# A change to a kernel

A Trainium2 kernel in raw Bass. Each change is traced through the code before it is run; then its result is given, and at the end why.

## The inputs

From the reference program:

~~~python
kernel_name = 'mk_decoder_preln_d2_seqx_r8_204d01'
~~~

The reference program's inputs, by name, type and shape:

~~~text
x: float32 [16, 128, 256]
ctx_2048: float32 [16, 128, 256]
L0_attn_Wq: float32 [256, 2048]
L0_attn_bq: float32 [2048]
L0_attn_Wk: float32 [256, 512]
L0_attn_bk: float32 [512]
L0_attn_Wv: float32 [256, 512]
L0_attn_bv: float32 [512]
L0_attn_Wo: float32 [2048, 256]
L0_attn_bo: float32 [256]
L0_attn_sinks: float32 [32]
L0_xattn_q_w: float32 [256, 256]
L0_xattn_q_b: float32 [256]
L0_xattn_k_w: float32 [256, 256]
L0_xattn_k_b: float32 [256]
L0_xattn_v_w: float32 [256, 256]
L0_xattn_v_b: float32 [256]
L0_xattn_k_img_w: float32 [256, 256]
L0_xattn_k_img_b: float32 [256]
L0_xattn_v_img_w: float32 [256, 256]
L0_xattn_v_img_b: float32 [256]
L0_xattn_o_w: float32 [256, 256]
L0_xattn_o_b: float32 [256]
L0_xattn_norm_q_w: float32 [256]
L0_xattn_norm_k_w: float32 [256]
L0_xattn_norm_k_img_w: float32 [256]
L0_ffn_router_weight: float32 [64, 256]
L0_ffn_router_bias: float32 [64]
L0_ffn_expert_bias: float32 [64, 256]
L1_attn_Wq: float32 [256, 256]
L1_attn_Wk: float32 [64, 256]
L1_attn_Wv: float32 [64, 256]
L1_attn_memory: float32 [64, 64]
L1_attn_memory_norm: float32 [64, 1]
L1_attn_memory_weight: float32 [1]
L1_xattn_Wh: float32 [2, 128, 128]
L1_xattn_wg_w: float32 [256, 256]
L1_xattn_wo_w: float32 [256, 256]
L1_xattn_gn_gamma: float32 [256]
L1_xattn_gn_beta: float32 [256]
L1_ffn_gate_weight: float32 [8, 256]
L1_ffn_gate_up_proj: float32 [8, 1024, 256]
L1_ffn_down_proj: float32 [8, 256, 512]
~~~

## The kernel

This version passes the check below. Parts that the changes do not touch are left out, as marked.

~~~python
from contextlib import ExitStack
import numpy as np
import concourse.bass as bass
from concourse import mybir
F32 = mybir.dt.float32
H16 = mybir.dt.float16
BF16 = mybir.dt.bfloat16
I32 = mybir.dt.int32
ALU = mybir.AluOpType
ACT = mybir.ActivationFunctionType
AX = mybir.AxisListType
NSEQ, T, DM = 16, 128, 256
P = 128
KT_ = DM // P
NH0, NKV, D0, G0, WIN = 32, 8, 64, 4, 32
NBLK = T // WIN
SCALE0 = float(D0) ** -0.5
MASKED = -1.0e30
NHX, DHX = 16, 16
NHM, DHM, NQM = 8, 8, 4
E0, TOP0 = 64, 8
NE, NI = 8, 512
# ... lines 23 to 28 stand in the diff
    "product": ["keys0", "kv0", "q0a", "q0b", "s0p0", "s0p1", "pv0", "wo0", "qkv1", "s1p0", "s1p1", "pv1",
                "wo1", "rl", "rwT", "eb", "qkv3", "mem", "s3ap0", "s3ap1", "pv3a", "s3bp0", "s3bp1", "pv3b",
                "mixqkv", "mixs"],
# ... lines 32 to 46 left out
def at(name, it, u):
    _, k, uses = MEMBER.get(name, (name, 0, 1))
    return it * uses + (k + 1)
TURNS = NSEQ // 2
# ... lines 51 to 76 left out
def all_turns(eng, own, order, stages, turn):
# ... lines 78 to 83 left out
    with eng.Fori(0, TURNS - 1) as it:
        own.enter(it)
# ... lines 86 to 88 left out
        own.leave(TURNS - 1)
# ... lines 90 to 93 left out
def program(nc, a, out):
    with ExitStack() as ctx:
        def sb(name, shape, dt=F32):
            return ctx.enter_context(nc.sbuf_tensor(name, shape, dt))
# ... lines 98 to 100 left out
        def sig(name, u=""):
            name = f"{MEMBER.get(name, (name,))[0]}{u}"
            if name not in sigs:
                sigs[name] = sem("s_" + name)
            return sigs[name]
        def two(name, shape, dt=F32):
            return [sb(f"{name}{u}", shape, dt) for u in range(2)]
        PS = [ctx.enter_context(nc.psum_tensor(f"ps{u}", [P, 4, 512], F32)) for u in range(2)]
        ident = sb("ident", [P, P])
        identb, identm = sb("identb", [P, P], H16), sb("identm", [P, P], BF16)
        eps = sb("eps", [P, 4])
        minus_half = eps[:, 3:4]
        decay = sb("decay", [P, 2, T])
        iota8 = sb("iota8", [P, NE])
        rows = sb("rows", [P, 9, DM])
        BO, QB, KB, VB, OB, NQ, NK_, GAM, BET = range(9)
        mem = sb("mem", [P, 65])
        memw = sb("memw", [P, 4])
# ... lines 119 to 125 stand in the diff
        xr, xn = two("xr", [P, DM]), two("xn", [P, DM])
        bst, mv, rstd = two("bst", [P, 6]), two("mv", [P, 2]), two("rstd", [P, 6])
        xT, cT = two("xT", [P, KT_, T]), two("cT", [P, KT_, T])
        big = two("big", [P, 2048])
        kf = two("kf", [P, 2, 512])
        ptf = two("ptf", [P, 2048])
        pt_h = [b[:, 0:1024].bitcast(H16) for b in ptf]
        pt_l = [b[:, 1024:2048].bitcast(H16) for b in ptf]
        st32 = two("st32", [P, 4, 32])
        qf = [b[:, 0:DM] for b in big]
        kvf = [b[:, DM:3 * DM].rearrange("p (a d) -> p a d", a=2) for b in big]
        af2 = [b[:, 3 * DM:4 * DM] for b in big]
        af = two("af", [P, DM])
# ... lines 139 to 145 stand in the diff
            def two_a(name, shape, dt=F32):
                return [sb_a(f"{name}{u}", shape, dt) for u in range(2)]
            b0, spread = sb_a("b0", [64, 1152], H16), sb_a("spread", [64, 1152], H16)
            wq_h, wq_l = sb_a("wq_h", [P, KT_, 2048], H16), sb_a("wq_l", [P, KT_, 2048], H16)
            wk_h, wk_l = sb_a("wk_h", [P, KT_, 512], H16), sb_a("wk_l", [P, KT_, 512], H16)
            wv_h, wv_l = sb_a("wv_h", [P, KT_, 512], H16), sb_a("wv_l", [P, KT_, 512], H16)
# ... lines 152 to 160 left out
            xT_h, xT_l = two_a("xT_h", [P, KT_, 160], H16), two_a("xT_l", [P, KT_, 160], H16)
            qhl = two_a("qhl", [P, 2048])
            q_h = [b[:, 0:1024].bitcast(H16) for b in qhl]
            q_l = [b[:, 1024:2048].bitcast(H16) for b in qhl]
            k_h, k_l = two_a("k_h", [P, 4, 160], H16), two_a("k_l", [P, 4, 160], H16)
            v_h, v_l = two_a("v_h", [P, 1024], H16), two_a("v_l", [P, 1024], H16)
            qp, kp = v_h, v_l
            vp1 = [two_a(f"vp1{p}", [P, NHX, DHX + 1], H16) for p in "hl"]
            vp3 = [two_a(f"vp3{p}", [P, NHM, DHM + 1], H16) for p in "hl"]
            lg, wt = two_a("lg", [P, 2, E0]), two_a("wt", [P, T])
            sinkT = sb_a("sinkT", [P, 32])
        experts = sb("experts", [P, NE, 2 * 2048 + 2 * 1024], H16)
        GU_H, GU_L, DN_H, DN_L = [slice(a, b) for a, b in ((0, 2048), (2048, 4096), (4096, 5120), (5120, 6144))]
        chosen4, rest4 = sb("chosen4", [P, 2, 4, NE]), sb("rest4", [P, 4, NE])
        lg4, where4 = sb("lg4", [P, 4, NE]), sb("where4", [P, 4, NE])
        tops = sb("tops", [P, 3, NSEQ])
        chosen = sb("chosen", [P, 5, NE], H16)
        ranks, filled = sb("ranks", [P, 4, NE]), sb("filled", [P, NE])
        slot_f, slots = sb("slot_f", [P, 2, NSEQ]), sb("slots", [P, 2, NSEQ], I32)
        table_f = sb("table_f", [P, 4, NE])
# ... lines 181 to 187 stand in the diff
            return PS[u][:, b, :].bitcast(H16)
        ps_all = [PS[u][:, :, :].rearrange("p b n -> p (b n)") for u in range(2)]
        def q_table(t, n):
            return t[:, None, :].to_broadcast([P, n, 512])
        def k_table(t, n):
            v = t[:]
            return bass.AP(v.tensor, v.offset, [v.ap[0], [0, n], [G0 * WIN, NBLK], [1, WIN]])
# ... lines 195 to 202 left out
        class Own:
# ... lines 204 to 208 left out
            def mark(self, ins):
                ins.then_inc(self.sem, 1)
                self.n += 1
            def wait(self):
                self.eng.wait_ge(self.sem, self.value())
            def link(self, ins):
                self.mark(ins)
                self.wait()
            def enter(self, it):
                self.base, self.n, self.it = self.base + self.n, 0, it
            def leave(self, turns):
# ... lines 220 to 226 stand in the diff
        BTURNS = NSEQ // 4
        def four(bufs, lo, w):
            return [x[:] for x in bufs] + [x[:, lo:lo + w] for x in ptf]
        xr_b, xn_b, af_b = four(xr, 0, DM), four(xn, 256, DM), four(af, 512, DM)
# ... lines 231 to 247 stand in the diff
            return PS[0][:, 2 * (n % 2), :]
        def ps_up(n):
            return PS[0][:, 2 * (n % 2) + 1, :]
        def ps_xT():
            return PS[1][:, 0, 0:DM]
        def ps_y():
            return PS[1][:, 1, 0:DM]
        def ps_hT(n):
            return PS[1][:, 2 + n % 2, :]
        def tensor_b(pe, mm, mm3):
            def ranked(it):
                pe.wait_ge(sig("b_chosen"), it + 1)
                pe.matmul(ps_b(0, 1, 5 * NE, 256), tri[:, 0:P], chosen[:].rearrange("p b e -> p (b e)"),
                          start=True, stop=False, skip_group_check=True)
                for i in range(4):
                    m = pe.matmul(ps_b(0, 1, (4 - i) * NE, 256 + (i + 1) * NE).rearrange("p (b e) -> p b e", e=NE),
                                  tri[:, P:2 * P], chosen[:, i:i + 1, :].to_broadcast([P, 4 - i, NE]),
                                  start=False, stop=False, skip_group_check=True)
                m.then_inc(sig("b_ranks"), 1)
            for it in range(BTURNS):
                def W(name, u):
                    pe.wait_ge(sig(name, u), at(name, it, u))
# ... lines 270 to 274 left out
                def b1(u):
                    W("b_xT", u)
                    pe.wait_ge(sig("mixT"), 1)
                    for h in range(2):
                        mm(ps_b(u, 0, P, h * P), mixT[:, h, :], vall[:, 4 * it + u, h, :], True, True)
# ... lines 280 to 305 left out
            def turned_rows(j):
                pe.wait_ge(sig(f"row_in{j % 6}"), 16 * (j // 6 + 1))
                if j >= 1:
                    pe.wait_ge(sig("c_xl"), j)
                else:
                    for u in range(4):
                        pe.wait_ge(sig("b_xT5", u), BTURNS)
                for k in range(KT_):
                    m = pe.transpose(ps_xT()[:, k * P:(k + 1) * P], row_in[j % 6][:, k * P:(k + 1) * P], ident[:])
                m.then_inc(sig("c_xT"), 1)
            expert = {}
            def hidden(j):
# ... lines 318 to 323 left out
                for k in range(KT_):
                    xh, xl = [x[j % 2][:, k * P:(k + 1) * P] for x in (xTh, xTl)]
                    for g, o in ((0, ps_gate(j)), (1, ps_up(j))):
                        c = k * 1024 + g * NI
                        wh_, wl_ = [experts[:, bass.ds(e, 1), w.start + c:w.start + c + NI].rearrange("p o n -> p (o n)")
# ... lines 329 to 339 left out
            def down(j):
                pe.wait_ge(sig("c_hh"), j + 1)
                pe.wait_ge(sig("c_hl"), j + 1)
                if j >= 1:
                    pe.wait_ge(sig("c_yo"), j)
                e = expert[j]
                for i in range(4):
                    hh, hl = [h[j % 2][:, i * P:(i + 1) * P] for h in (hTh, hTl)]
                    dh, dl = [experts[:, bass.ds(e, 1), w.start + i * DM:w.start + (i + 1) * DM]
                              .rearrange("p o n -> p (o n)") for w in (DN_H, DN_L)]
                    m = mm3(ps_y(), hh, hl, dh, dl, i == 0, i == 3)
# ... lines 351 to 355 left out
            for n in range(NB + 2):
                if n < NB:
                    expert[n] = pe.value_load(blocks[0:1, 1, n:n + 1], min_val=0, max_val=NE - 1)
                if n + 1 < NB:
                    turned_rows(n + 1)
                if n < NB:
                    hidden(n)
                if 1 <= n <= NB:
                    turned_hidden(n - 1)
# ... lines 365 to 370 stand in the diff
                    f(to[u], ps_b(u, 1, DM), ACT.Copy).then_inc(sig(done, u), 1)
                def w_high(p):
                    act.wait_ge(sig(f"w{p}_in"), 32 * (it + 1))
                    f(experts[:, 2 * it + p, GU_H], stage_gu[p], ACT.Copy)
# ... lines 375 to 388 stand in the diff
                    act.wait_ge(sig("c_gu"), j - 1)
                f(xTh[j % 2], ps_xT(), ACT.Copy).then_inc(sig("c_xh"), 1)
# ... lines 391 to 395 left out
            def hidden_high(j):
                act.wait_ge(sig("c_hT"), j + 1)
                if j >= 2:
                    act.wait_ge(sig("c_y"), j - 1)
                f(hTh[j % 2], ps_hT(j), ACT.Copy).then_inc(sig("c_hh"), 1)
# ... lines 401 to 408 stand in the diff
                    rows_high(n + 1)
                if n < NB:
                    silu(n)
                if 1 <= n <= NB:
# ... lines 413 to 415 left out
        def vector_b(dve, own):
            tt, ts, cp, red = dve.tensor_tensor, dve.tensor_scalar, dve.tensor_copy, dve.tensor_reduce
# ... lines 418 to 424 stand in the diff
            own = Own(dve, "dve_own_b")
            link, mark = own.link, own.mark
            mark(dve.memset(chosen[:], 0.0))
            link(ts(filled[:], iota8[:], float(REGION), None, ALU.mult))
            xs = xall[:].rearrange("p (i u) d -> p i u d", u=4)
            iota = iota8[:, None, :].to_broadcast([P, 4, NE])
            def wide(v):
                return v[:, :, None].to_broadcast([P, 4, NE])
            def first_largest(of, value, place, picked):
                link(red(value, of, AX.X, ALU.max))
                link(tt(where4[:], of, wide(value), ALU.is_equal))
                link(stt(where4[:], where4[:], -float(NE), iota, ALU.mult, ALU.add))
                link(red(place, where4[:], AX.X, ALU.min))
                link(ts(place, place, float(NE), None, ALU.add))
                link(tt(picked, iota, wide(place), ALU.is_equal))
            def chosen_of(it):
                best, best2, place = [tops[:, n, 4 * it:4 * it + 4] for n in range(3)]
                first_largest(lg4[:], best, place, chosen4[:, 0])
# ... lines 443 to 449 stand in the diff
                        filled[:, None, :].to_broadcast([P, 4, NE]), ALU.add))
                link(tt(filled[:], filled[:], total[:, 4 * NE:5 * NE], ALU.add))
                link(tt(chosen4[:], chosen4[:], ranks[:, None, :, :].to_broadcast([P, 2, 4, NE]), ALU.mult))
                link(red(slot_f[:, :, 4 * it:4 * it + 4], chosen4[:], AX.X, ALU.add))
                cp(slots[:, :, 4 * it:4 * it + 4], slot_f[:, :, 4 * it:4 * it + 4]).then_inc(sig("b_slots"), 1)
            for it in range(BTURNS):
                def W(name, u):
                    dve.wait_ge(sig(name, u), at(name, it, u))
# ... lines 458 to 463 left out
                def norm(u, n, x, to):
                    W(f"b_rstd{n}", u)
                    return ts(to[u], x, mv_b[u][:, 0:1], rstd_b[u][:, 0:1], ALU.subtract, ALU.mult)
# ... lines 467 to 473 left out
                def b2n(u):
                    link(stt(xn_b[u], ps_b(u, 0, DM), mv_b[u][:, 0:1], rows[:, GAM, :], ALU.subtract, ALU.mult))
                    W("b_rstdg", u)
                    link(stt(xn_b[u], xn_b[u], rstd_b[u][:, 0:1], rows[:, BET, :], ALU.mult, ALU.add))
                    S(u, stt(af_b[u], ps_b(u, 0, DM, DM), 0.0, xn_b[u], ALU.max, ALU.mult), "b_a")
# ... lines 479 to 481 left out
                    stats(u, "5", xs[:, it, u, :])
                def b4n(u):
# ... lines 484 to 489 stand in the diff
                def w_low(p, part):
                    e = experts[:, 2 * it + p, :]
                    if part == 0:
                        dve.wait_ge(sig(f"w{p}_hi"), it + 1)
                        tt(e[:, GU_L], stage_gu[p], e[:, GU_H], ALU.subtract)
                    else:
                        tt(e[:, DN_L], stage_dn[p], e[:, DN_H], ALU.subtract).then_inc(sig(f"w{p}_lo"), 1)
# ... lines 497 to 510 left out
                w_low(0, 1)
                each(b2n)
                w_low(1, 0)
# ... lines 514 to 519 stand in the diff
            slots_of(BTURNS - 1)
            limits, number = route[:, 0:16], route[:, 16:16 + NB]
            before = route[:, 16 + NB:].rearrange("p (e f) -> p e f", f=NE)
            many, upto = [table_f[:, n, :] for n in range(2)]
            rows16 = row_out[0][:, 0:16 * NE].rearrange("p (e k) -> p e k", e=NE)
            sums8 = row_out[0][:, 0:NE * NE].rearrange("p (e f) -> p e f", e=NE)
            done8 = vall[:].rearrange("p b h e -> p (b h e)")[:, 0:NB * NE].rearrange("p (j e) -> p j e", e=NE)
            held8 = vall[:].rearrange("p b h e -> p (b h e)")[:, 512:512 + NB * NE].rearrange("p (j e) -> p j e", e=NE)
            link(stt(table_f[:, 2, :], iota8[:], -float(REGION), filled[:], ALU.mult, ALU.add))
            link(tt(rows16, table_f[:, 2, :][:, :, None].to_broadcast([P, NE, 16]),
                    limits[:, None, :].to_broadcast([P, NE, 16]), ALU.is_gt))
            link(red(many, rows16, AX.X, ALU.add))
            link(tt(sums8, many[:, None, :].to_broadcast([P, NE, NE]), before, ALU.mult))
            link(red(upto, sums8, AX.X, ALU.add))
            link(tt(done8, upto[:, None, :].to_broadcast([P, NB, NE]), number[:, :, None].to_broadcast([P, NB, NE]), ALU.is_le))
            link(red(block_f[:, 1, :], done8, AX.X, ALU.add))
            link(tt(held8, done8, many[:, None, :].to_broadcast([P, NB, NE]), ALU.mult))
            link(red(block_f[:, 0, :], held8, AX.X, ALU.add))
            link(tt(block_f[:, 0, :], number, block_f[:, 0, :], ALU.subtract))
            link(stt(block_f[:, 0, :], block_f[:, 1, :], float(REGION // P), block_f[:, 0, :], ALU.mult, ALU.add))
# ... lines 540 to 550 stand in the diff
                    dve.wait_ge(sig("c_gu"), j - 1)
                tt(xTl[j % 2], ps_xT(), xTh[j % 2], ALU.subtract).then_inc(sig("c_xl"), 1)
            def product(j):
# ... lines 554 to 556 left out
                tt(prod[j % 2], sil[j % 2], ps_up(j), ALU.mult).then_inc(sig("c_prod"), 1)
            def hidden_low(j):
# ... lines 559 to 561 left out
                tt(hTl[j % 2], ps_hT(j), hTh[j % 2], ALU.subtract).then_inc(sig("c_hl"), 1)
            rows_low(0)
            for n in range(NB + 2):
                if n + 1 < NB:
                    rows_low(n + 1)
                if n < NB:
# ... lines 568 to 593 stand in the diff
                    pool.wait_ge(sig(f"b_var{n}", u), at(f"b_var{n}", it, u))
                    y = rstd_b[u][:, 0:1]
                    own.link(pool.tensor_tensor(y, mv_b[u][:, 1:2], eps[:, e:e + 1], ALU.add))
# ... lines 597 to 600 left out
                    rs(u, "g", 2)
                if it > 0:
                    send(it - 1)
# ... lines 604 to 620 stand in the diff
                sp.wait_ge(sig("mixqkv_out", u), at("mixqkv_out", TURNS - 1, u))
            for it in range(BTURNS):
                for p in range(2):
# ... lines 624 to 651 stand in the diff
            def load(dst, src, name="consts"):
                sp.dma_start(dst, src).then_inc(sig(name), 16)
            for u in range(2):
                sp.dma_start(xin[u][:], A["x"][u]).then_inc(sig(f"x_in{u}"), 16)
                sp.dma_start(cin[u][:], A["ctx"][u]).then_inc(sig(f"x_in{u}"), 16)
# ... lines 657 to 659 left out
            load(kf[1][:], A["wv"], "w_in")
            load(ptf[0][0:64, 0:1152], A["b0"], "w_in")
            load(ptf[1][0:64, 0:1152], A["spread"], "w_in")
# ... lines 663 to 669 stand in the diff
            load(mem[64:128, :], A["mem"])
            for i in range(9):
                load(rows[:, i, :], A["rows"][i:i + 1, :].to_broadcast([P, DM]))
            load(xn[0][:], A["mask"])
# ... lines 674 to 682 stand in the diff
            cs = A["ctx"].rearrange("(i u) p d -> i u p d", u=2)
            with sp.Fori(0, NSEQ // 2 - 1) as it:
                for u in range(2):
                    sp.wait_ge(sig("ln0", u), at("ln0", it, u))
                    sp.wait_ge(sig("tr0", u), at("tr0", it, u))
                    nx = bass.ds(it + 1, 1)
                    sp.dma_start(xin[u][:], xs[nx, u].rearrange("o p d -> (o p) d")).then_inc(sig(f"x_in{u}"), 16)
                    sp.dma_start(cin[u][:], cs[nx, u].rearrange("o p d -> (o p) d")).then_inc(sig(f"x_in{u}"), 16)
            sync_b(sp)
        @block.tensor
        def _(pe):
# ... lines 694 to 705 left out
            pe.wait_ge(sig("consts"), 16 * n_consts)
            pe.wait_ge(sig("w_ready"), 3)
            turn = [None, None]
            def W(name, u):
                pe.wait_ge(sig(name, u), at(name, turn[u], u))
# ... lines 711 to 919 left out
        def _(act):
            own = Own(act, "act_own", PER["act"])
# ... lines 922 to 927 left out
            f(wv_h[:], kf[1][:], ACT.Copy).then_inc(sig("w_high"), 1)
            act.wait_ge(sig("consts"), 16 * n_consts)
# ... lines 930 to 932 left out
            f(identb[:], ident[:], ACT.Copy).then_inc(sig("w_ready"), 1)
            f(memw[:, 1:2], memw[:, 0:1], ACT.Exp, scale=-1.0).then_inc(sig("memw"), 1)
            act.preload_act_table_set("exp_and_others")
            turn = [None, None]
            def W(name, u):
                act.wait_ge(sig(name, u), at(name, turn[u], u))
# ... lines 939 to 944 left out
            def v0h(u):
                W("kv0", u)
                f(v_h[u][:], ps_all[u][:, 1024:2048], ACT.Copy).then_inc(sig("v0h", u), 1)
# ... lines 948 to 951 left out
            def q_high(u, h):
                W(f"q0r{h}", u)
                d, b = [x.rearrange("p (a h m) -> p a h m", a=2, h=2)[:, :, h, :] for x in (q_h[u], big[u][:])]
                f(d, b, ACT.Copy).then_inc(sig(f"q0h{h}", u), 1)
# ... lines 956 to 967 left out
            def turned_high(u, n, h):
                W(f"pT{n}{h}", u)
                c = slice(1024 * h, 1024 * h + 1024)
                f(pt_h[u][:, c], ps_all[u][:, c], ACT.Copy).then_inc(sig(f"pt{n}h{h}", u), 1)
# ... lines 972 to 976 left out
            def rms(u, n, src, y):
                W(f"{n}f", u)
                o = (3 if n == "q1" else 4) * DM
                f(big[u][:, o:o + DM], src, ACT.Square, scale=float(DM) ** -0.5, accum_out=y[:, 1:2]).then_inc(sig(f"{n}ms", u), 1)
            def qkT(u, tr, nm, nk):
                W(tr, u)
                f((pt_h if nk == 8 else qp)[u][:, 0:1024], psb(u, 0), ACT.Copy).then_inc(sig(nm, u), 1)
            def a15(u):
                W("rlm", u)
                f(lg[u][:, 0, :], lg[u][:, 0, :], ACT.Exp, accum_out=sm[u][:, 8:9]).then_inc(sig("rle", u), 1)
            def a19(u):
                W("sgm", u)
                f(af2[u], af2[u], ACT.Tanh, scale=0.5).then_inc(sig("sge", u), 1)
            def a31(u):
                W("mixqkv", u)
                f(big[u][:, 0:512], ps_f(u, 0), ACT.Copy).then_inc(sig("mixqkv_out", u), 1)
# ... lines 993 to 1011 left out
            all_turns(act, own, SCALAR_TURN, stages, turn)
            scalar_b(act, f)
        @block.gpsimd
        def _(pool):
# ... lines 1016 to 1022 stand in the diff
            for i, e in enumerate((EPS_LN, EPS_RMS, EPS_GN, -0.5)):
                own.mark(pool.memset(eps[:, i:i + 1], e))
            own.wait()
            def W(name, u):
                pool.wait_ge(sig(name, u), at(name, turn[u], u))
# ... lines 1028 to 1039 left out
            all_turns(pool, own, POOL_TURN, stages, turn)
            pool_b(pool)
        @block.vector
        def _(dve):
            own = Own(dve, "dve_own", PER["dve"])
            link, mark = own.link, own.mark
            tt, ts, cp, red = dve.tensor_tensor, dve.tensor_scalar, dve.tensor_copy, dve.tensor_reduce
            stt = dve.scalar_tensor_tensor
            mark(dve.memset(acc[:], 0.0))
            for u in range(2):
                for v in (vp1, vp3):
                    mark(dve.memset(v[0][u][:], 1.0))
                    mark(dve.memset(v[1][u][:], 0.0))
            dve.wait_ge(sig("w_high"), 1)
            for n in range(2):
                mark(tt(wq_l[:, n, :], big[n][:], wq_h[:, n, :], ALU.subtract))
# ... lines 1056 to 1062 stand in the diff
            dve.wait_ge(sig("w_ready"), 3)
            dve.wait_ge(sig("memw"), 1)
            link(ts(sinkT[:], sinkT[:], 1.0 / SCALE0, None, ALU.mult))
            link(ts(memw[:, 2:3], memw[:, 1:2], 1.0, None, ALU.add))
            link(dve.reciprocal(memw[:, 2:3], memw[:, 2:3]))
            link(ts(memw[:, 3:4], memw[:, 2:3], -1.0, 1.0, ALU.mult, ALU.add))
            turn = [None, None]
            def W(name, u):
                dve.wait_ge(sig(name, u), at(name, turn[u], u))
# ... lines 1072 to 1077 left out
            def norm(u, n, x):
                W(f"rstd{n}", u)
                S(u, ts(xn[u][:], x, mv[u][:, 0:1], rstd[u][:, 0:1], ALU.subtract, ALU.mult), f"ln{n}")
            def l0(u):
                dve.wait_ge(sig(f"x_in{u}"), turn[u] * 32 + 32)
                link(tt(xr[u][:], xin[u][:], rows[:, BO, :], ALU.add))
                stats(u, 0, xin[u][:])
            def a0(u):
# ... lines 1086 to 1088 left out
                link(tt(xT_l[u][:, :, 32:160], ps_f(u, 0, 256).rearrange("p (k t) -> p k t", k=2),
                        xT_h[u][:, :, 32:160], ALU.subtract))
                for d, b in ((q_h, xT_h), (q_l, xT_l)):
                    v = b[u][:]
                    last = cp(d[u][:, 0:512].rearrange("p (k i c) -> p k i c", k=KT_, i=NBLK),
                              bass.AP(v.tensor, v.offset, [v.ap[0], [160, KT_], [WIN, NBLK], [1, 2 * WIN]]))
                    if b is xT_h:
                        mark(last)
                S(u, last, "xT0")
            def rope_sin(srcb, dst, shape, sin):
                w = srcb.shape[1] // 2
                A_, B_, dA, dB = [shape(b) for b in (srcb[:, 0:w], srcb[:, w:2 * w], dst[:, 0:w], dst[:, w:2 * w])]
                mark(tt(dA, B_, sin, ALU.mult))
# ... lines 1102 to 1126 left out
            def q_turned(u, h):
                if h == 0:
                    own.wait()
# ... lines 1130 to 1155 left out
            def turned_low(u, n, h):
                W(f"pt{n}h{h}", u)
                c = slice(1024 * h, 1024 * h + 1024)
                last = tt(pt_l[u][:, c], ps_all[u][:, c], pt_h[u][:, c], ALU.subtract)
# ... lines 1160 to 1174 left out
            def pack(u, dst, srcf, nh, dh, order, done=None):
# ... lines 1176 to 1179 left out
                last = tt(d[:, :, :, 1, :], s, d[:, :, :, 0, :], ALU.subtract)
# ... lines 1181 to 1209 left out
            def maxima(u, n, h):
# ... lines 1211 to 1215 left out
                scale = float(DHX if n == "1" else DHM) ** -0.5
# ... lines 1217 to 1258 left out
            def a19(u):
# ... lines 1260 to 1263 left out
                own.wait()
# ... lines 1265 to 1289 left out
            def a22(u, half):
                n = "3" + "ab"[half]
                last = heads_out(u, n, af[u][:, half * P:(half + 1) * P], DHM)
# ... lines 1293 to 1300 left out
            def a31(u):
                W("mixqkv", u)
                apart(dve)
                mark(cp(vall[:].rearrange("p (i u) h d -> p i u (h d)", u=2)[:, bass.ds(turn[u], 1), u, :],
# ... lines 1305 to 1309 left out
            stages = {
                "l0": l0, "n0": lambda u: norm(u, 0, xin[u][:]), "a0v": a0, "k0": a1, "v0": a1v, "k0l": a1k,
# ... lines 1312 to 1329 left out
            all_turns(dve, own, VECTOR_TURN, stages, turn)
            vector_b(dve, own)
def shape_constants():
    f = np.float32
    inv = (f(1.0) / (f(10000.0) ** (np.arange(0, D0, 2, dtype=f) / f(D0)))).astype(f)
    ang = (np.arange(T, dtype=f)[None, :] * np.tile(inv, 4)[:, None]).astype(f).astype(np.float64)
    def cols(m):
        return np.broadcast_to(m.reshape(P, NBLK, 1, WIN), (P, NBLK, G0, WIN)).reshape(P, 512).astype(f)
    r, c = np.arange(P)[:, None] % WIN, np.arange(64)[None, :]
    seen = (c > r) & (c <= r + WIN)
    masks = np.stack([seen & (c >= WIN)] + [seen] * (NBLK - 1), 1)
    gam = 1.0 - 2.0 ** (-5.0 - np.arange(2))
# ... lines 1342 to 1347 stand in the diff
            spread[row + g, 0:512].reshape(NBLK, G0, WIN)[:, g] = 1
            spread[row + g, 512 + g * P:512 + (g + 1) * P] = 1
        spread[row, 1024:1152] = 1
    return {
# ... lines 1352 to 1357 stand in the diff
                                 .astype(f), (P, 16 + NB + NE * NE)).copy(),
    }
def layout(x, ctx_2048, **w):
# ... lines 1361 to 1369 left out
    sinks = np.broadcast_to(sinks[:, None, :, :, None], (G0, WIN, 4, 2, NBLK)).reshape(P, 32)
    b0 = np.zeros((64, 1152), np.float32)
    for row in (0, 32):
        b0[row:row + 4, 0:512], b0[row:row + 4, 512:640], b0[row, 640:1152] = bq, bk, w[L0 + "bv"]
    mem = np.concatenate([w[M + "memory"], w[M + "memory_norm"]], 1)
    d = {
        "x": x, "ctx": ctx_2048, "wq": tiles(wq), "wk": tiles(wk), "wv": tiles(w[L0 + "Wv"]), "wo": wo,
        "b0": b0, "sinkT": sinks,
        "wx": np.stack([tiles(w[X0 + n].T) for n in ("q_w", "k_img_w", "v_img_w", "o_w")], 1),
        "rows": np.stack([w[L0 + "bo"], w[X0 + "q_b"], w[X0 + "k_img_b"], w[X0 + "v_img_b"], w[X0 + "o_b"],
                          w[X0 + "norm_q_w"], w[X0 + "norm_k_img_w"], w["L1_xattn_gn_gamma"],
                          w["L1_xattn_gn_beta"]]),
        "rw": tiles(w["L0_ffn_router_weight"].T), "rb": w["L0_ffn_router_bias"][None],
        "ebias": w["L0_ffn_expert_bias"],
        "wm": tiles(np.concatenate([w[M + "Wq"].T, w[M + "Wk"].T, w[M + "Wv"].T], 1)),
        "mem": mem, "memw": w[M + "memory_weight"][None],
        "wh": w["L1_xattn_Wh"].transpose(1, 0, 2),
        "wgo": np.stack([tiles(w["L1_xattn_wg_w"]), tiles(w["L1_xattn_wo_w"])], 1),
        "gw": tiles(w["L1_ffn_gate_weight"].T),
# ... lines 1389 to 1394 left out
    return {k: np.ascontiguousarray(v) for k, v in d.items()}
def kernel(**inputs):
    import concourse.bacc as _bacc
    from concourse.bass_utils import run_bass_kernel_spmd as _run
    nc = _bacc.Bacc("TRN2", target_bir_lowering=False, num_devices=1)
    data = layout(**{k: np.asarray(v) for k, v in inputs.items()})
    arrays, args = {}, {}
# ... lines 1402 to 1407 stand in the diff
~~~

## The check

Each version is built for the chip and then run in the instruction-level simulator with its race detector on. The run must end, and the outputs must be finite and agree with the reference within bounds. A version can fail by a data race, a semaphore race, a deadlock, NaN or inf, wrong values, a read of memory that it has not written, or a refusal by the build. The simulator fills memory that was never written with NaN and refuses most reads of bytes that still belong to an earlier tile.

## Change 1, to the kernel above

~~~diff
--- before.py
+++ after.py
@@ -23,6 +23,7 @@
 REGION, NB = NSEQ * T, (2 * NSEQ * T + NE * (P - 1)) // P
 SLOTS = NE * REGION + P * (NB - 2 * NSEQ + 1)
 SLOTS += -SLOTS % (15 * P)
+RW, WEIGHT, PLACE = DM + 4, DM, DM + 1
 EPS_LN, EPS_RMS, EPS_GN = 1e-5, 1e-6, 1e-3
 SOFT = ("0", "1", "3a", "3b")
 FAMILIES = {
@@ -119,7 +120,8 @@
         wgo = sb("wgo", [P, 2, KT_, DM])
         gw = sb("gw", [P, KT_, NE])
         acc = sb("acc", [P, 2, T])
-        mixT = sb("mixT", [P, 2, T])
+        blank, token = sb("blank", [P, RW]), sb("token", [P, NSEQ], I32)
+        mixT = blank[:, 0:DM].rearrange("p (h t) -> p h t", h=2)
         xall = sb("xall", [P, NSEQ, DM])
         vall = sb("vall", [P, NSEQ, 2, P])
         xin, cin = two("xin", [P, DM]), two("cin", [P, DM])
@@ -139,7 +141,7 @@
         aT = two("aT", [P, KT_, T])
         sm = two("sm", [P, 16])
         tri, route = sb("tri", [P, 2 * P], H16), sb("route", [P, 16 + NB + NE * NE])
-        scratch = nc.dram_tensor("scratch", (SLOTS, DM), F32, kind="Internal").ap()
+        scratch = nc.dram_tensor("scratch", (SLOTS, RW), F32, kind="Internal").ap()
         with ExitStack() as first_part:
             def sb_a(name, shape, dt=F32):
                 return first_part.enter_context(nc.sbuf_tensor(name, shape, dt))
@@ -181,7 +183,7 @@
         block_f, blocks = sb("block_f", [P, 2, NB]), sb("blocks", [P, 2, NB], I32)
         gate_w = sb("gate_w", [P, 3, NSEQ])
         A = a
-        n_consts = 16 + 2 + 9 + 3
+        n_consts = 18 + 2 + 9 + 3
         def ps_f(u, b, w=512, o=0):
             return PS[u][:, b, o:o + w]
         def psb(u, b):
@@ -220,7 +222,12 @@
                 assert self.n == self.per_turn, (self.sem, self.n, self.per_turn)
                 self.base, self.n, self.it = self.base + turns * self.per_turn, 0, None
         PER = {"act": 0, "pool": 14, "pool_b": 12, "dve": 170, "dve_b": 44, "dve_c": 26}
-        sent = [x[:].rearrange("p k t -> p (k t)") for x in cT] + [x[:, 1792:2048] for x in ptf]
+        rows_f = rows[:].rearrange("p i d -> p (i d)")
+        sent_w = [rows_f[:, 0:4 * RW].rearrange("p (u c) -> p u c", c=RW),
+                  rows_f[:, 4 * RW:6 * RW].rearrange("p (u c) -> p u c", c=RW)]
+        parcel = [[rows_f[:, u * RW:(u + 1) * RW] for u in range(4)],
+                [rows_f[:, u * RW:(u + 1) * RW] for u in (4, 5)] + [x[:, 1560:1560 + RW] for x in ptf]]
+        sent = [x[:, 0:DM] for x in parcel[0]]
         stage_gu = [b[:] for b in big]
         stage_dn = [b[:].rearrange("p a n -> p (a n)") for b in kf]
         CLEARED = 16 * (SLOTS // (15 * P))
@@ -231,17 +238,16 @@
         xT_b, aT_b = [four([x[:].rearrange("p k t -> p (k t)") for x in bufs], lo, DM)
                       for bufs, lo in ((xT, 1024), (aT, 1280))]
         bst_b, mv_b, rstd_b = four(bst, 1536, 6), four(mv, 1544, 2), four(rstd, 1552, 6)
-        row_in = [ptf[0][:, n * DM:(n + 1) * DM] for n in range(6)]
+        row_in = [ptf[0][:, n * RW:(n + 1) * RW] for n in range(6)]
         row_out = [ptf[1][:, n * DM:(n + 1) * DM] for n in range(3)]
-        xTh = [ptf[0][:, 1536 + n * P:1536 + (n + 1) * P].bitcast(H16) for n in range(2)]
-        xTl = [ptf[0][:, 1792 + n * P:1792 + (n + 1) * P].bitcast(H16) for n in range(2)]
+        xTh = [ptf[0][:, 1560 + n * P:1560 + (n + 1) * P].bitcast(H16) for n in range(2)]
+        xTl = [xin[0][:, n * P:(n + 1) * P].bitcast(H16) for n in range(2)]
         v32 = vall[:].rearrange("p b h e -> p (b h e)")
         sil = [v32[:, n * NI:(n + 1) * NI] for n in range(2)]
         prod = [v32[:, (2 + n) * NI:(3 + n) * NI] for n in range(2)]
         hTh = [v32[:, 2048 + n * 256:2048 + (n + 1) * 256].bitcast(H16) for n in range(2)]
         hTl = [v32[:, 2560 + n * 256:2560 + (n + 1) * 256].bitcast(H16) for n in range(2)]
-        e32 = experts[:].rearrange("p e n -> p (e n)")
-        back = [[e32[:, (2 * b + k) * 512:(2 * b + k + 1) * 512].bitcast(F32) for k in range(2)] for b in range(NSEQ)]
+        out_rows = out.rearrange("b t d -> (b t) d")
         def ps_b(u, bank, w=512, o=0):
             return PS[u // 2][:, 2 * (u % 2) + bank, o:o + w]
         def ps_gate(n):
@@ -365,6 +371,10 @@
                 if n >= 2:
                     down(n - 2)
         def scalar_b(act, f):
+            def gate_exp(it):
+                gap = gate_w[:, 0, 4 * it:4 * it + 4]
+                act.wait_ge(sig("gate_gap"), it + 1)
+                f(gap, gap, ACT.Exp).then_inc(sig("gate_exp"), 1)
             for it in range(BTURNS):
                 def out_of_psum(u, ready, to, done):
                     act.wait_ge(sig(ready, u), at(ready, it, u))
@@ -375,14 +385,17 @@
                     f(experts[:, 2 * it + p, DN_H], stage_dn[p], ACT.Copy).then_inc(sig(f"w{p}_hi"), 1)
                 for u in range(4):
                     out_of_psum(u, "b_tr", xT_b, "b_xT")
+                if it > 0:
+                    gate_exp(it - 1)
                 w_high(0)
                 for u in range(4):
                     out_of_psum(u, "b_atr", aT_b, "b_aT")
                 w_high(1)
                 for u in range(4):
                     out_of_psum(u, "b_tr5", xT_b, "b_xT5")
-            act.wait_ge(sig("gate_gap"), 1)
-            f(gate_w[:, 0], gate_w[:, 0], ACT.Exp).then_inc(sig("gate_exp"), 1)
+                for u in range(4):
+                    f(parcel[1][u][:, 0:DM], sent[u], ACT.Copy).then_inc(sig("b_twin"), 1)
+            gate_exp(BTURNS - 1)
             def rows_high(j):
                 act.wait_ge(sig("c_xT"), j + 1)
                 if j >= 2:
@@ -401,8 +414,8 @@
             def answer(j):
                 act.wait_ge(sig("c_y"), j + 1)
                 if j >= 3:
-                    act.wait_ge(sig(f"row_out{j % 3}"), 16 * (j // 3))
-                f(row_out[j % 3], ps_y(), ACT.Copy).then_inc(sig("c_yo"), 1)
+                    act.wait_ge(sig("landed"), 16 * (j - 2))
+                f(row_out[j % 3], ps_y(), ACT.Copy, scale=row_in[j % 6][:, WEIGHT:WEIGHT + 1]).then_inc(sig("c_yo"), 1)
             rows_high(0)
             for n in range(NB + 2):
                 if n + 1 < NB:
@@ -418,7 +431,7 @@
             stt = dve.scalar_tensor_tensor
             accf = acc[:].rearrange("p h t -> p (h t)")
             own.link(tt(accf, accf, decay[:].rearrange("p h t -> p (h t)"), ALU.mult))
-            mixf = mixT[:].rearrange("p h t -> p (h t)")
+            mixf = mixT.rearrange("p h t -> p (h t)")
             dve.wait_ge(sig("cleared"), CLEARED)
             own.link(stt(mixf, accf, -1.0, accf, ALU.mult, ALU.max))
             ts(mixf, mixf, 1.0, None, ALU.max).then_inc(sig("mixT"), 1)
@@ -443,7 +456,18 @@
                 link(stt(rest4[:], chosen4[:, 0], MASKED, lg4[:], ALU.mult, ALU.add))
                 first_largest(rest4[:], best2, place, chosen4[:, 1])
                 tt(chosen[:, 0:4, :], chosen4[:, 0], chosen4[:, 1], ALU.add).then_inc(sig("b_chosen"), 1)
+                tt(gate_w[:, 0, 4 * it:4 * it + 4], best2, best, ALU.subtract).then_inc(sig("gate_gap"), 1)
+            def weights_of(it):
+                dve.wait_ge(sig("gate_exp"), it + 1)
+                e, total = [gate_w[:, n, 4 * it:4 * it + 4] for n in (0, 2)]
+                first = sent_w[0][:, :, WEIGHT]
+                link(ts(total, e, 1.0, None, ALU.add))
+                link(dve.reciprocal(first, total))
+                mark(tt(sent_w[1][:, :, WEIGHT], first[:, 0:2], e[:, 0:2], ALU.mult))
+                for u in (2, 3):
+                    mark(tt(parcel[1][u][:, WEIGHT:WEIGHT + 1], first[:, u:u + 1], e[:, u:u + 1], ALU.mult))
             def slots_of(it):
+                weights_of(it)
                 dve.wait_ge(sig("b_ranks"), it + 1)
                 total = ps_b(0, 1, 5 * NE, 256)
                 link(tt(ranks[:], total[:, 0:4 * NE].rearrange("p (b e) -> p b e", e=NE),
@@ -484,6 +508,12 @@
                     if u == 0 and it > 0:
                         dve.wait_ge(sig("sent"), 128 * it)
                     S(u, norm(u, "5", xs[:, it, u, :], sent), "b_ln5")
+                def places():
+                    t = token[:, 4 * it:4 * it + 4]
+                    mark(cp(sent_w[0][:, :, PLACE].bitcast(I32), t))
+                    mark(cp(sent_w[1][:, :, PLACE].bitcast(I32), t[:, 0:2]))
+                    for u in (2, 3):
+                        mark(cp(parcel[1][u][:, PLACE:PLACE + 1].bitcast(I32), t[:, u:u + 1]))
                 def b6(u):
                     W("b_gate", u)
                     mark(cp(lg4[:, u, :], ps_b(u, 0, NE)))
@@ -514,6 +544,7 @@
                 w_low(1, 1)
                 each(b4)
                 each(b4n)
+                places()
                 each(b6)
                 own.wait()
             chosen_of(BTURNS - 1)
@@ -540,11 +571,6 @@
             link(ts(block_f[:, 0, :], block_f[:, 0, :], float(P), None, ALU.mult))
             link(ts(block_f[:, 1, :], block_f[:, 1, :], float(NE - 1), None, ALU.min))
             cp(blocks[:], block_f[:]).then_inc(sig("blocks"), 1)
-            tt(gate_w[:, 0], tops[:, 1, :], tops[:, 0, :], ALU.subtract).then_inc(sig("gate_gap"), 1)
-            dve.wait_ge(sig("gate_exp"), 1)
-            link(ts(gate_w[:, 2], gate_w[:, 0], 1.0, None, ALU.add))
-            link(dve.reciprocal(gate_w[:, 1], gate_w[:, 2]))
-            link(tt(gate_w[:, 2], gate_w[:, 1], gate_w[:, 0], ALU.mult))
             def rows_low(j):
                 dve.wait_ge(sig("c_xh"), j + 1)
                 if j >= 2:
@@ -568,26 +594,17 @@
                     product(n)
                 if 1 <= n <= NB:
                     hidden_low(n - 1)
-            for g in range(4):
-                dve.wait_ge(sig(f"back{g}"), 128)
-                for k in range(2):
-                    for b in range(4 * g, 4 * g + 4):
-                        last = stt(xall[:, b, :], back[b][k], gate_w[:, 1 + k, b:b + 1], xall[:, b, :], ALU.mult, ALU.add)
-                        if k == 0:
-                            mark(last)
-                    if k == 0:
-                        own.wait()
-                last.then_inc(sig("c_out"), 1)
         def pool_b(pool):
             own = Own(pool, "pool_own_b")
             def send(it):
                 if it == 0:
                     pool.wait_ge(sig("cleared"), CLEARED)
+                pool.wait_ge(sig("b_twin"), 4 * it + 4)
                 pool.wait_ge(sig("b_slots"), it + 1)
                 for u in range(4):
                     for k in range(2):
                         place = slots[:, k, 4 * it + u:4 * it + u + 1]
-                        pool.indirect_dma_start(scratch, bass.IndirectOffsetOnAxis(ap=place, axis=0), sent[u], None)\
+                        pool.indirect_dma_start(scratch, bass.IndirectOffsetOnAxis(ap=place, axis=0), parcel[k][u], None)\
                             .then_inc(sig("sent"), 16)
             for it in range(BTURNS):
                 def rs(u, n, e):
@@ -604,17 +621,19 @@
                 for u in range(4):
                     rs(u, "5", 0)
             send(BTURNS - 1)
-            for n in range(3):
-                pool.wait_ge(sig(f"row_out{n}"), 16 * (NB // 3))
-            for b in range(NSEQ):
-                for k in range(2):
-                    pool.indirect_dma_start(back[b][k], None, scratch,
-                                            bass.IndirectOffsetOnAxis(ap=slots[:, k, b:b + 1], axis=0))\
-                        .then_inc(sig(f"back{b // 4}"), 16)
+            pool.wait_ge(sig("stored"), 16 * (BTURNS + 1))
+            for j in range(NB):
+                pool.wait_ge(sig("c_yo"), j + 1)
+                if j >= 1:
+                    pool.wait_ge(sig("landed"), 16 * j)
+                place = row_in[j % 6][:, PLACE:PLACE + 1].bitcast(I32)
+                pool.indirect_dma_start(out_rows, bass.IndirectOffsetOnAxis(ap=place, axis=0), row_out[j % 3], None,
+                                        compute_op=ALU.add).then_inc(sig("landed"), 16)
         def sync_b(sp):
             def load(p, e):
                 sp.dma_start(stage_gu[p], A["gu"][e]).then_inc(sig(f"w{p}_in"), 16)
                 sp.dma_start(stage_dn[p], A["dn"][e]).then_inc(sig(f"w{p}_in"), 16)
+            outs = out.rearrange("b t d -> t b d")
             sp.wait_ge(sig("mixT"), 1)
             for u in range(2):
                 sp.wait_ge(sig("mixs", u), at("mixs", TURNS - 1, u))
@@ -624,28 +643,21 @@
                     if it > 0:
                         sp.wait_ge(sig(f"w{p}_lo"), it)
                     load(p, 2 * it + p)
+                for u in range(4):
+                    sp.wait_ge(sig("b_var5", u), it + 1)
+                sp.dma_start(outs[:, 4 * it:4 * it + 4, :], xall[:, 4 * it:4 * it + 4, :]).then_inc(sig("stored"), 16)
             sp.wait_ge(sig("sent"), 128 * BTURNS)
             sp.wait_ge(sig("blocks"), 1)
             place = {}
             def rows_in(j):
                 if j >= 6:
-                    sp.wait_ge(sig("c_xT"), j - 5)
+                    sp.wait_ge(sig("landed"), 16 * (j - 5))
                 place[j] = sp.value_load(blocks[0:1, 0, j:j + 1], min_val=0, max_val=SLOTS - P)
                 sp.dma_start(row_in[j % 6], scratch[bass.ds(place[j], P), :]).then_inc(sig(f"row_in{j % 6}"), 16)
-            def rows_out(j):
-                sp.wait_ge(sig("c_yo"), j + 1)
-                sp.dma_start(scratch[bass.ds(place[j], P), :], row_out[j % 3]).then_inc(sig(f"row_out{j % 3}"), 16)
-            for j in range(6):
+            for j in range(NB):
                 rows_in(j)
-            for j in range(NB):
-                if j + 6 < NB:
-                    rows_in(j + 6)
-                rows_out(j)
-            outs = out.rearrange("b t d -> t b d")
-            for g in range(4):
-                sp.wait_ge(sig("c_out"), g + 1)
-                sp.dma_start(outs[:, 4 * g:4 * g + 4, :], xall[:, 4 * g:4 * g + 4, :]).then_inc(sig("stored"), 16)
-            sp.wait_ge(sig("stored"), 64)
+            sp.wait_ge(sig("stored"), 16 * (BTURNS + 1))
+            sp.wait_ge(sig("landed"), 16 * NB)
         block = ctx.enter_context(nc.Block())
         @block.sync
         def _(sp):
@@ -663,7 +675,7 @@
             consts = [(ident, "ident"), (cosI, "cosI"), (sinI, "sinI"), (sinkT, "sinkT"),
                       (decay, "decay"), (iota8, "iota8"), (wo, "wo"), (wx, "wx"), (rw, "rw"),
                       (ebias, "ebias"), (wm, "wm"), (wh, "wh"), (wgo, "wgo"), (gw, "gw"),
-                      (tri, "tri"), (route, "route")]
+                      (tri, "tri"), (route, "route"), (blank, "blank"), (token, "token")]
             for t, n in consts:
                 load(t[:], A[n])
             load(mem[0:64, :], A["mem"])
@@ -674,9 +686,10 @@
             load(rb[:], A["rb"].to_broadcast([P, E0]))
             load(memw[:, 0:1], A["memw"].to_broadcast([P, 1]))
             assert len(consts) + 2 + 9 + 3 == n_consts
-            sp.wait_ge(sig("zeros"), 9)
+            sp.wait_ge(sig("consts"), 16 * n_consts)
             rows_of = scratch.rearrange("(c p) d -> p c d", p=P)
-            nothing = mixT[:].rearrange("p h t -> p (h t)")[:, None, :].to_broadcast([P, 15, DM])
+            nothing = blank[:, None, :].to_broadcast([P, 15, RW])
+            sp.dma_start(out[NSEQ], blank[:, 0:DM]).then_inc(sig("stored"), 16)
             for i in range(SLOTS // (15 * P)):
                 sp.dma_start(rows_of[:, 15 * i:15 * i + 15, :], nothing).then_inc(sig("cleared"), 16)
             xs = A["x"].rearrange("(i u) p d -> i u p d", u=2)
@@ -1016,7 +1029,6 @@
             for n in range(2):
                 for b in (xT_h, xT_l, k_h, k_l):
                     pool.memset(b[n][:], 0.0).then_inc(sig("zeros"), 1)
-            pool.memset(mixT[:], 0.0).then_inc(sig("zeros"), 1)
             turn = [None, None]
             own = Own(pool, "pool_own", PER["pool"])
             link = own.link
@@ -1056,7 +1068,7 @@
             mark(tt(b0[32:64, :], ptf[0][32:64, 0:1152], b0[32:64, :], ALU.subtract))
             mark(tt(wk_l[:], kf[0][:], wk_h[:], ALU.subtract))
             link(tt(wv_l[:], kf[1][:], wv_h[:], ALU.subtract))
-            dve.wait_ge(sig("zeros"), 9)
+            dve.wait_ge(sig("zeros"), 8)
             dve.memset(sm[0][:], 0.0).then_inc(sig("w_ready"), 1)
             dve.wait_ge(sig("consts"), 16 * n_consts)
             dve.memset(sm[1][:], 0.0).then_inc(sig("w_ready"), 1)
@@ -1342,6 +1354,8 @@
     expo = np.arange(T)[None, :] - np.arange(T)[:, None]
     d = np.where(expo[None] <= 0, gam[:, None, None] ** expo[None], 0.0)
     dn = d / np.sqrt(d.sum(-1))[:, None, :] / np.sqrt(float(P))
+    blank = np.zeros((P, RW), f)
+    blank.view(np.int32)[:, PLACE] = P * NSEQ + np.arange(P)
     spread = np.zeros((64, 1152), f)
     for row in (0, 32):
         for g in range(4):
@@ -1352,6 +1366,7 @@
         "spread": spread, "ident": np.eye(P, dtype=f), "cosI": cols(np.cos(ang)), "sinI": cols(np.sin(ang)),
         "mask": np.where(masks, f(0), f(MASKED)).reshape(P, NBLK * 64).astype(f),
         "decay": np.ascontiguousarray(dn.transpose(2, 0, 1)).astype(f),
+        "token": (P * np.arange(NSEQ)[None, :] + np.arange(P)[:, None]).astype(np.int32), "blank": blank,
         "iota8": np.broadcast_to(np.arange(NE, dtype=f), (P, NE)).copy(),
         "tri": np.concatenate([np.triu(np.ones((P, P)), 1), np.ones((P, P))], 1).astype(np.float16),
         "route": np.broadcast_to(np.concatenate([P * np.arange(16), np.arange(NB), np.tril(np.ones((NE, NE))).ravel()])
@@ -1402,6 +1417,6 @@
     for name, v in data.items():
         arrays[f"in_{name}"] = v
         args[name] = nc.dram_tensor(f"in_{name}", v.shape, mybir.dt.from_np(v.dtype), kind="ExternalInput").ap()
-    out = nc.dram_tensor("out_0", (NSEQ, T, DM), F32, kind="ExternalOutput").ap()
+    out = nc.dram_tensor("out_0", (NSEQ + 1, T, DM), F32, kind="ExternalOutput").ap()
     program(nc, args, out)
-    return _run(nc, [arrays], core_ids=[0]).results[0]["out_0"]
+    return _run(nc, [arrays], core_ids=[0]).results[0]["out_0"][:NSEQ]
~~~

### Trace

1. The diff in order.
- RW=260, WEIGHT=256 and PLACE=257 are added.
- `mixT` becomes a view of the new `blank`; `token` is new.
- scratch rows widen to RW; n_consts becomes 32.
- `parcel`, `sent` and `sent_w` move into `rows` and `ptf`.
- row_in gets pitch 260, xTh moves to ptf[0][1560:1816], xTl to xin[0]; `back` goes.
- ACT gains `gate_exp(it)`, twin copies and a scale in `answer`.
- DVE gains `weights_of` and `places` and loses the final combination.
- Pool sends parcels, then scatter-adds into `out`.
- SP stores xall inside the B loop and clears from `blank`.
- The "zeros" count drops to 8, host constants are added, and `out` gains one sequence.

2. Counts. The consts list was 16 and gains blank and token: 18+2+9+3 = 32, which meets the assertion. Pool's zeros are 2*4 = 8 after the mixT memset goes, matching DVE's wait. NB = (4096+1016)//128 = 39. SLOTS = 16384+1024 = 17408, rounded to 19200, so there are ten clearing DMAs and CLEARED is 160.

3. Overlaps. `rows` is 2304 columns. Parcels take 0..1559, while GAM starts at 1792 and BET at 2048, so b2n's operands survive. In ptf, the last B statistics end at 1558; parcel[1][2] and [3] use 1560..1819. Six row_in buffers end at 1560, and xTh fills 1560..1815. xTh overlaps parcel[1][2], but ACT writes it after c_xT, which follows a row load that SP issues after `sent >= 512`. xTl's 256 columns fit xin[0], whose last printed users belong to part A. Any B-stage read of rows 0..6 in left-out lines is not visible.

4. Does a parcel change while being sent? b4n at u=0 waits `sent >= 128*it`. ACT's twin copies follow b_tr5, which depends on the norm outputs, so they inherit that wait. `places()` follows b4n on DVE. weights_of(it-1) writes column 256 before its own send, after the previous turn's wait for the older one. Its marked writes are covered by later links before b_slots. send(it) waits for b_twin 4, 8, 12, 16 and b_slots 1..4. Both parcels are complete at those waits.

5. Can gate_exp lock up? ACT in turn 1 handles b_tr, then waits gate_gap 1, then w_high(0). DVE must reach chosen_of(0) before needing w0_hi of turn 1, and slots_of(0) after feeding b_tr. The calls stand in left-out lines 497-510; no printed line shows a cycle. For turn 3 both calls follow the loop on DVE, and ACT's last gate_exp follows its loop, so the tail moves.

6. Weights. e = exp(best2-best), first = 1/(1+e), second = e/(1+e). sent_w[0][:, :,256] is [P,4]; the second parcel takes two columns by a strided view and two separately. These are SBUF fp32 operands, legal on DVE. Token indices reach 2047 and are exact through DVE's copies. The blank's PLACE bits, 2048+p, move only by DMA.

7. Scatter indices. A block starts at a multiple of 128, and clearing gives row r the index 2048 + r%128. Padding indices in one block are thus distinct. Real tokens enter one expert once, because the second choice masks the first. Largest index is 2175, inside 17*128 = 2176 rows. Padding data and weight are zero. Is repeated accumulation across blocks ordered? Pool waits `landed >= 16*j` before scatter j: 16 before j=1, 320 before j=20, 608 before j=38. That is the completion wait the Trainium skill's DMA page asks for.

8. Buffer reuse. answer(3) waits landed 16, so scatter 0 has read row_out[0]; answer(38) waits 576, scatter 35. rows_in(6) waits landed 16, so scatter 0 finished with row_in[0]; that also follows PE's transpose and ACT's scale read through c_yo. rows_in(38) waits 528, scatter 32. The scale operand is an SBUF [P,1] fp32 value per partition, which ACTIVATE accepts, and its row is the output row of ps_y.

9. Output stores. SP waits all four b_var5 at it+1, after the final xall values used by stats. "stored" gets the blank store plus four, 80 in full; Pool waits 16*5 before the first add. SP loads weights for a turn before waiting for that turn's b_var5, so no cycle forms there. SP ends on stored 80 and landed 624.

10. Who protects `blank`? SP waits all consts, 512, before reading it. Then `sp.dma_start(out[NSEQ], blank[:, 0:DM])` increments stored, not cleared. DVE waits only `cleared >= 160` before `stt(mixf, ...)` overwrites those columns. Is this a read against a write with no order? The Trainium skill's DMA page says completion is not FIFO per issuing engine, yet on one queue of one SDMA engine a later descriptor's completion guarantees that the earlier one finished reading. Both the blank store and the clearings come from SP with 128 as slowest dimension, so all 16 engines carry each. The full 160 therefore implies that the store's reads ended on every engine. Its write is covered by stored 80. The order rests on the queue rule, not on the store's own semaphore; a detector ignoring that rule would report a race.

11. Space. blank replaces mixT for 16 bytes more per partition and token adds 64. The growth is small.

12. Weighing. Arithmetic, indices, semaphore totals and reuse all close. The riskiest new access is the out[NSEQ] read of blank against DVE's mixf write, closed by `dve.wait_ge(sig("cleared"), CLEARED)` with same-queue read order. The unseen position of slots_of is the other uncertainty. A pass is the forecast, with a data race at blank as the chief alternative.

Verdict before the run: it passes the check (chance of passing: 62 in 100).

### Result

The version failed with a data race.

~~~text
RaceCondition: Single-core race (core 0)
WRITE(xall) without proper synchronization with prior op READ(xall) that updates s_stored to 32, but this WRITE only waited on s_stored >= 16. The prior op is SDMA packets on HWDGE queue of SP (qSPDynamicHW) engines 0,1,2,3,4,5,6,7,8,9,10,11,12,13,14,15 (#85 on engine 0).
Prior Instruction I-152 :  SP DMACopy wait:S[s_b_var3]>=1 out=[dt.float32@out_0_set:[[256, 128], [32768, 4], [1, 256]]] in=[dt.float32@xall_set:[[4096, 128], [256, 4], [1, 256]]] queue=qSPDynamicHW mode=Copy oob_is_err=True cce_op=AluOpType.bypass single_packet=False ant_dge_precooked=True  update:S[s_stored]+=16
Current Instruction I-13553 : DVE TensorTensor wait:S[s_b_product0]>=2 out=[dt.float32@xall_set:[[4096, 128], [1, 256]]] in=[dt.float32@ps0_set:[[2048, 128], [1, 256]], dt.float32@xall_set:[[4096, 128], [1, 256]]] op=AluOpType.add  update:S[s_dve_own_b]++1
~~~

## Trying a fix

The message sets DVE's add into `xall`, which waits `b_product0` at 2, against SP's first `xall` store. That store takes `stored` to 32, after the blank store's 16, and itself waits only `s_b_var3 >= 1`. `sig("b_var5", u)` maps the stage to its family, so with u=3 it names a semaphore that earlier variance stages also raise. Pool waits for it through `at(...)`, but the change's `sp.wait_ge(sig("b_var5", u), it + 1)` counts one increment per turn. In turn 0 an earlier stage already supplies 1, before `b4` has updated `xall`. The repair must supply the family count for stage 5. Correcting the store's wait suits this better than holding DVE back, since the store must carry the updated values. The change's other printed waits on family stages show no such slip.

~~~diff
--- before.py
+++ after.py
@@ -645,5 +645,5 @@
                     load(p, 2 * it + p)
                 for u in range(4):
-                    sp.wait_ge(sig("b_var5", u), it + 1)
+                    sp.wait_ge(sig("b_var5", u), at("b_var5", it, u))
                 sp.dma_start(outs[:, 4 * it:4 * it + 4, :], xall[:, 4 * it:4 * it + 4, :]).then_inc(sig("stored"), 16)
             sp.wait_ge(sig("sent"), 128 * BTURNS)
~~~

`at("b_var5", it, u)` holds each store until the stage-5 statistics of its four tiles, which read `xall` after its last update, so the store neither races nor takes old values. SP has already issued the turn's loads, and DVE reaches those statistics without a later SP action, so no cycle appears. No count or space changes. The remaining risks are left-out uses of `rows` under the parcels and faults later in the expert blocks that the race hid. Chance of passing: 77 in 100.

The patched version passed the check.

The run confirms that waiting for the family count of `b_var5` removes the race. The patch cures the fault: the store now follows the add it must carry. It gives up no part of the change, only the early start that was wrong. Whether the kept line `pe.wait_ge(sig("b_xT5", u), BTURNS)` also counts short of its family rests on the left-out `MEMBER`; the patched version passed with it. The patched version was not run on a chip.

## Why change 1 failed

The deciding rule is in two printed helpers: `sig` maps a member to its family's counter through `MEMBER`, and `at` returns `it * uses + (k + 1)`. The family entry that holds `b_var5` is in left-out lines; the message shows the mapping, since it names the counter `s_b_var3`, where an unmapped `b_var5` with u=3 would be `s_b_var53`. Before the change, the `xall` stores waited for `c_out`, raised after DVE's last writes.

A chip would be exposed too: the store may copy `xall` before the add, and the later scatter-adds never restore the missing term.

The trace in hindsight. Step 9 went wrong: "SP waits all four b_var5 at it+1, after the final xall values used by stats." It took `b_var5` for a semaphore of its own that rises once per turn. Pool's `rs(u, "g", 2)` and `rs(u, "5", 0)` both wait with `at(f"b_var{n}", it, u)`, so plain `it + 1` breaks the convention. That could be seen before the run. Step 9's totals of 80 and 624 are right but say nothing about when each store reads.

Step 12 therefore named the wrong riskiest access. The `blank` read of step 10 is the same in the patched version, which drew no report. The read order taken there from the DMA page stands, with 128 partitions spreading each transfer over 16 engines.

To carry over. When a change adds a wait on a signal whose name is mapped to a shared counter, compute the threshold with the helper the other waiters use, and ask which earlier member could already meet the plain turn count.
